# A change to a kernel

A Trainium2 kernel in raw Bass. Each change is traced through the code before it is run; then its result is given, and at the end why.

## The inputs

The reference program's inputs, by name, type and shape:

~~~text
x: float32 [16, 128, 128]
cond_1024: float32 [16, 128]
fside_BxSx3_0: float32 [16, 128, 3]
L0_cond_norm1_w: float32 [128]
L0_cond_qkv_w: float32 [384, 128]
L0_cond_q_norm_w: float32 [8]
L0_cond_k_norm_w: float32 [8]
L0_cond_proj_w: float32 [128, 128]
L0_cond_proj_b: float32 [128]
L0_cond_norm2_w: float32 [128]
L0_cond_w1: float32 [341, 128]
L0_cond_w3: float32 [341, 128]
L0_cond_w2: float32 [128, 341]
L0_cond_ada_w: float32 [768, 128]
L0_cond_ada_b: float32 [768]
L1_cond_norm_g: float32 [128]
L1_cond_norm_b: float32 [128]
L1_cond_Wq: float32 [128, 128]
L1_cond_bq: float32 [128]
L1_cond_Wk: float32 [128, 128]
L1_cond_bk: float32 [128]
L1_cond_Wv: float32 [128, 128]
L1_cond_bv: float32 [128]
L1_cond_emb_W: float32 [128, 256]
L1_cond_emb_b: float32 [256]
L1_cond_sn_g: float32 [128]
L1_cond_sn_b: float32 [128]
L1_cond_out_W: float32 [128, 128]
L1_cond_out_b: float32 [128]
~~~

## The kernel

This version passes the check below. Parts that the changes do not touch are left out, as marked.

~~~python
import math
import numpy as np
import concourse.bass as bass
from concourse import mybir
from concourse.alu_op_type import AluOpType as ALU
from contextlib import ExitStack
F32 = mybir.dt.float32
BF16 = mybir.dt.bfloat16
I32 = mybir.dt.int32
ACT = mybir.ActivationFunctionType
X_AXIS = mybir.AxisListType.X
B, T, D = 16, 128, 128
H = 16
DH = D // H
ROPE = DH // 6 * 6
AXES = ROPE // 2
# ... lines 17 to 24 stand in the diff
PAIRS = H // 2
VW = 32
EPS0, EPS1 = 1e-6, 1e-5
SCALE = DH ** -0.5
# ... lines 29 to 34 left out
A1, S1, G1, GB1, A2, S2, G2, A3, S3, GATE, GO, NMOD = range(12)
R_ADA, R_N1, R_PB, R_N2, R_NG, R_NB, R_BK, R_EB, R_SG, R_SB, R_OB, NROW = 0, 6, 7, 8, 9, 10, 11, 12, 14, 15, 16, 17
TBL = 4 * DH
LEAD = 5
def is_seq(b):
    return not isinstance(b, int) or 0 <= b < B
# ... lines 41 to 64 stand in the diff
    ctx = ExitStack()
    with ctx:
        def sb(name, shape, dt=F32):
            return ctx.enter_context(nc.sbuf_tensor(name, shape, dt))
        def sem(name):
            return ctx.enter_context(nc.semaphore(name))
# ... lines 71 to 73 left out
        blocks = sb("blocks", [128, 128])
# ... lines 75 to 93 left out
        w1T = sb("w1T", [128, FC * 128])
        w3T = sb("w3T", [128, FC * 128])
        w2T = sb("w2T", [128, FC, D])
        lin = sb("lin", [128, 3, D])
        outw = sb("outw", [128, D])
        nbb = sb("nbb", [128, 128])
        bias_qv = sb("bias_qv", [128, 2 * D])
        bias_k = sb("bias_k", [128, 1])
# ... lines 102 to 107 left out
        mods = sb("mods", [128, B, NMOD])
# ... lines 109 to 113 left out
        big = sb("big", [128, B, D])
        ms = sb("ms", [128, B])
        ry = sb("ry", [128, B])
        rt = sb("rt", [128, B])
# ... lines 118 to 140 left out
        rsum = sb("rsum", [128, H])
        o = sb("o", [128, H, DH])
# ... lines 143 to 180 stand in the diff
        ld_x = sem("ld_x")
        ld_small = sem("ld_small")
# ... lines 183 to 188 left out
        seeded = sem("seeded")
# ... lines 190 to 224 left out
        s_oT = sem("s_oT")
        s_proj = sem("s_proj")
# ... lines 227 to 245 stand in the diff
        b_y = sem("b_y")
        c_bn = sem("c_bn")
        c_ctx = sem("c_ctx")
# ... lines 249 to 260 stand in the diff
        c_qs = sem("c_qs")
        c_qsum = sem("c_qsum")
        c_qv = sem("c_qv")
        c_qvb = sem("c_qvb")
        c_qx = sem("c_qx")
        c_qxT = sem("c_qxT")
        c_qxTp = sem("c_qxTp")
        c_rstd = sem("c_rstd")
        c_xc = sem("c_xc")
        c_xs = sem("c_xs")
# ... lines 271 to 278 stand in the diff
        d_hs = sem("d_hs")
        d_op = sem("d_op")
        d_rstd = sem("d_rstd")
        d_th = sem("d_th")
        d_xc = sem("d_xc")
        d_xs = sem("d_xs")
# ... lines 285 to 291 stand in the diff
        V_ANG, V_COND = 8, 10
        block = ctx.enter_context(nc.Block())
        def rsqrt(v, sm, base, y_, s_, t_):
            n = base
            def did(ins):
                nonlocal n
                n += 1
                ins.then_inc(sm, 1)
                v.wait_ge(sm, n)
            did(nc.vector.tensor_scalar(t_.bitcast(I32), s_.bitcast(I32), 1, None, ALU.logical_shift_right))
            did(nc.vector.tensor_scalar(y_.bitcast(I32), t_.bitcast(I32), -1.0, float(MAGIC), ALU.mult, ALU.add))
            for _ in range(3):
                did(nc.vector.tensor_tensor(t_, y_, y_, ALU.mult))
# ... lines 305 to 446 stand in the diff
                v.wait_ge(sm, 1)
                q.tensor_scalar(mean[:, :], mean[:, :], 0.5, None, ALU.mult)
                q.tensor_scalar(ms[:, :], ms[:, :], 1.0 / D, EPS1, ALU.mult, ALU.add)
                q.scalar_tensor_tensor(rt[:, :], rt[:, :], 0.25, rt[:, :], ALU.mult, ALU.mult).then_inc(sm, 1)
                v.wait_ge(sm, 2)
# ... lines 452 to 606 stand in the diff
            for row, v, n in ((R_ADA, ada_b, 6), (R_N1, norm1_w, 1), (R_PB, proj_b, 1), (R_N2, norm2_w, 1),
                              (R_NG, norm_g, 1), (R_NB, norm_b, 1), (R_BK, bk, 1), (R_EB, emb_b, 2),
                              (R_SG, sn_g, 1), (R_SB, sn_b, 1), (R_OB, out_b, 1)):
                sp.dma_start(params_n[row:row + n, :], v.rearrange("(a n) -> a n", a=n)).then_inc(ld_small, 16)
            sp.dma_start(qkv_n[:, :, :], qkv_w.rearrange("(c p) f -> p c f", p=128)).then_inc(ld_qkv, 16)
            wait(sp, padded, 3)
            for w, wn in ((w1, w1_n), (w3, w3_n)):
                sp.dma_start(wn[:, 0:FC - 1, :], w[0:(FC - 1) * 128, :].rearrange("(c p) f -> p c f", p=128)).then_inc(ld_rest, 16)
                sp.dma_start(wn[0:LAST, FC - 1, :], w[(FC - 1) * 128:FFN, :]).then_inc(ld_rest, 16)
            sp.dma_start(w2_n[:, 0:FFN], w2).then_inc(ld_rest, 16)
            sp.dma_start(emb_n[:, :], emb_W).then_inc(ld_rest, 16)
            for i, w in enumerate((Wq, Wv, Wk)):
                sp.dma_start(lin_n[:, i, :], w).then_inc(ld_rest, 16)
            sp.dma_start(outw_n[:, :], out_W).then_inc(ld_rest, 16)
# ... lines 621 to 627 stand in the diff
        @block.gpsimd
        def _(g):
            q = nc.gpsimd
            q.memset(w1_n[:, FC - 1, :], 0.0).then_inc(padded, 1)
            q.memset(w3_n[:, FC - 1, :], 0.0).then_inc(padded, 1)
# ... lines 633 to 668 left out
            def step(t, p):
                b = t + 4
                if not is_seq(b):
                    return
                wait(g, s_parts, PARTS * (b - 2) + PARTS)
                g.wait_ge(s_qk, b + 1)
                f4 = rope[:, bass.ds(b, 1), :].rearrange("p a (u s d) -> p (a u) s d", u=2, s=2)
                qk4 = qk[p][:, :, :].rearrange("p (s h) d -> p s h d", s=2)
                rot4 = rot[p][:, :, :].rearrange("p (s h) d -> p s h d", s=2)
                pa4 = partner[:, :, :].rearrange("p (s h) d -> p s h d", s=2)
                q.tensor_tensor(rot4, qk4, f4[:, 0, :, :].unsqueeze(2).to_broadcast([128, 2, H, DH]), ALU.mult)
                for e in range(2):
                    last = q.tensor_tensor(pa4[:, :, :, e::2], qk4[:, :, :, 1 - e:ROPE:2],
                                           f4[:, 1, :, e:ROPE:2].unsqueeze(2).to_broadcast([128, 2, H, AXES]), ALU.mult)
                last.then_inc(s_rot, 1)
                g.wait_ge(s_rot, ROT * b + 1)
                q.tensor_tensor(rot[p][:, :, 0:ROPE], rot[p][:, :, 0:ROPE], partner[:, :, :], ALU.add).then_inc(s_rot, 1)
                g.wait_ge(s_ss, SEED * b + SEED)
                y_, s_, t_ = qv_y[p][:, :], qv_s[p][:, :], qv_t[:, :]
                for k in range(3):
                    q.tensor_tensor(t_, y_, y_, ALU.mult).then_inc(s_newton, 1)
                    g.wait_ge(s_newton, NEWT * b + 4 * k + 1)
                    q.tensor_tensor(t_, t_, s_, ALU.mult).then_inc(s_newton, 1)
                    g.wait_ge(s_newton, NEWT * b + 4 * k + 2)
                    q.tensor_tensor(t_, three_halves[:, :], t_, ALU.subtract).then_inc(s_newton, 1)
                    g.wait_ge(s_newton, NEWT * b + 4 * k + 3)
                    q.tensor_tensor(y_, y_, t_, ALU.mult).then_inc(s_newton, 1)
                    g.wait_ge(s_newton, NEWT * b + 4 * k + 4)
                g.wait_ge(s_rot, ROT * b + 2)
                q.tensor_tensor(rot[p][:, :, :], rot[p][:, :, :],
                                qv_y[p][:, :].unsqueeze(2).to_broadcast([128, 2 * H, DH]), ALU.mult).then_inc(s_rot, 1)
# ... lines 700 to 703 left out
        def _(a):
# ... lines 705 to 722 left out
            q.activation(ctanh[:, :], condT[:, :], ACT.Tanh, scale=0.5).then_inc(pv_a, 1)
            a.wait_ge(pt, P_W1)
            q.activation(w1T[:, :], bank[5][:, 0:FC * 128], ACT.Copy).then_inc(pv_a, 1)
            a.wait_ge(pt, P_W3)
            q.activation(w3T[:, :], bank[6][:, 0:FC * 128], ACT.Copy).then_inc(pv_a, 1)
# ... lines 728 to 734 stand in the diff
                def exp(c):
                    if is_seq(t):
                        a.wait_ge(s_e, NC * t + c + 1)
                        wait(a, s_o, NC * (t - 1) + c + 1)
                        q.activation(probs[c][:, :, :].rearrange("p h t -> p (h t)"), bank[E_BANK[c % 2]][:, :],
                                     ACT.Exp, scale=SCALE).then_inc(s_p, 1)
# ... lines 741 to 769 left out
                if is_seq(t + 4):
                    b = t + 4
                    q.activation(hT[q0][:, :], bank[W_BANK][:, 0:T], ACT.Identity,
                                 bias=mods[:, bass.ds(b, 1), S1:S1 + 1].rearrange("p a f -> p (a f)"),
                                 scale=mods[:, bass.ds(b, 1), A1:A1 + 1].rearrange("p a f -> p (a f)")).then_inc(s_hT, 1)
# ... lines 775 to 800 left out
                if is_seq(t - 1):
                    b = t - 1
                    q.activation(pr[:, :], bank[P_BANK][:, 0:T], ACT.Identity,
                                 bias=mods[:, bass.ds(b, 1), GB1:GB1 + 1].rearrange("p a f -> p (a f)"),
                                 scale=mods[:, bass.ds(b, 1), G1:G1 + 1].rearrange("p a f -> p (a f)")).then_inc(s_pr, 1)
# ... lines 806 to 820 left out
        def _(v):
# ... lines 822 to 828 left out
            for p in range(2):
                q.memset(parts[p][:, :, :, :].rearrange("p s h d -> p (s h d)").bitcast(F32), 0.0)
                q.memset(kT[p][:, :, :, :].rearrange("p j s t -> p (j s t)").bitcast(F32), 0.0)
                q.memset(vpad[p][:, :, :], 0.0).then_inc(seeded, 1)
            q.memset(mparts[:, :].bitcast(F32), 0.0).then_inc(seeded, 1)
# ... lines 834 to 840 stand in the diff
            did(q.tensor_scalar(turns[:, :], turns[:, :], -ROUND, None, ALU.add))
            did(q.scalar_tensor_tensor(r0, turns[:, :], -TWO_PI_A, posn[:, :], ALU.mult, ALU.add))
            did(q.scalar_tensor_tensor(r0, turns[:, :], -TWO_PI_B, r0, ALU.mult, ALU.add))
# ... lines 844 to 889 left out
            def step(t, p):
# ... lines 891 to 976 left out
                if is_seq(t - 1):
                    b = t - 1
# ... lines 979 to 985 stand in the diff
                    b = t + 1
                    v.wait_ge(s_max, NC * b + NC)
# ... lines 988 to 995 left out
        def _(e):
# ... lines 997 to 1026 left out
            for c in range(2):
                last = q.matmul(bank[4][:, c * B:(c + 1) * B], emb_n[:, c * 128:c * 128 + 128], csilu[:, :], start=True, stop=True)
# ... lines 1029 to 1035 stand in the diff
                    if not is_seq(t):
                        return
# ... lines 1038 to 1040 left out
                    for i in range(HPC):
                        h = c * HPC + i
                        dst = bank[E_BANK[c % 2]][:, i * T:(i + 1) * T]
# ... lines 1044 to 1156 left out
~~~

## The check

Each version is built for the chip and then run in the instruction-level simulator with its race detector on. The run must end, and the outputs must be finite and agree with the reference within bounds. A version can fail by a data race, a semaphore race, a deadlock, NaN or inf, wrong values, a read of memory that it has not written, or a refusal by the build. The simulator fills memory that was never written with NaN and refuses most reads of bytes that still belong to an earlier tile.

## Change 1, to the kernel above

~~~diff
--- before.py
+++ after.py
@@ -17,8 +17,10 @@
 FFN = int(2 * (4 * D) / 3)
 FC = -(-FFN // 128)
 LAST = FFN - (FC - 1) * 128
-GRP = 4
-NG = B // GRP
+UNIT = 2
+U = B // UNIT
+NG = 4
+GRP = B // NG
 SLOT = 64
 HPC = 4
 NC = H // HPC
@@ -41,24 +43,21 @@
 def wait(eng, sem, value):
     if not isinstance(value, int) or value > 0:
         eng.wait_ge(sem, value)
-def steps(eng, body):
-    first = 3
-    last = first + (B - LEAD - first) // 2 * 2
-    for t in range(-LEAD, first):
+def pipeline(eng, body, first, last, end, start):
+    last = first + (last - first) // 2 * 2
+    for t in range(start, first):
         body(t, t % 2)
     with eng.Fori(0, (last - first) // 2) as i:
         body(i * 2 + first, first % 2)
         body(i * 2 + (first + 1), (first + 1) % 2)
-    for t in range(last, B + 1):
+    for t in range(last, end):
         body(t, t % 2)
-def groups(eng, body):
-    body(0)
-    with eng.Fori(1, NG - 1) as g:
-        body(g)
-    body(NG - 1)
-def ahead(g, front):
-    if not isinstance(g, int) or g + 1 < NG:
-        front(g + 1)
+def steps(eng, body):
+    pipeline(eng, body, 3, B - LEAD, B + 1, -LEAD)
+def is_unit(u):
+    return not isinstance(u, int) or 0 <= u < U
+def units(eng, body, lead):
+    pipeline(eng, body, 2, U - lead, U, -lead)
 def dit_then_linear_attention(nc, x, cond, pos, norm1_w, qkv_w, q_norm_w, k_norm_w, proj_w, proj_b,
                               norm2_w, w1, w3, w2, ada_w, ada_b, norm_g, norm_b, Wq, bq, Wk, bk, Wv,
                               bv, emb_W, emb_b, sn_g, sn_b, out_W, out_b, out):
@@ -143,38 +142,39 @@
         oT = sb("oT", [128, T])
         pr = sb("pr", [128, T])
         x1 = sb("x1", [128, B, D])
-        gm = sb("gm", [128, GRP, 2])
-        gg = sb("gg", [128, GRP, 2])
+        def two(name, *shape):
+            return [sb(f"{name}{p}", [128, *shape]) for p in range(2)]
         rstd1 = sb("rstd1", [128, B])
-        xs4 = sb("xs4", [128, GRP, D])
-        hT4 = [sb(f"hT4{p}", [128, GRP, T]) for p in range(2)]
-        th = [sb(f"th{c}", [128, GRP * T]) for c in range(FC)]
-        yg = [sb(f"yg{c}", [128, GRP * T]) for c in range(FC)]
-        ff = [sb(f"ff{c}", [128, GRP * T]) for c in range(FC)]
-        fg = sb("fg", [128, GRP, T])
+        xs2 = two("xs2", UNIT, D)
+        hT2 = two("hT2", UNIT, T)
+        th = [sb(f"th{c}", [128, UNIT * T]) for c in range(FC)]
+        yg = [sb(f"yg{c}", [128, UNIT * T]) for c in range(FC)]
+        ff = [sb(f"ff{c}", [128, UNIT * T]) for c in range(FC)]
+        fg = sb("fg", [128, UNIT, T])
         x2 = sb("x2", [128, B, D])
         bn = sb("bn", [128, B, 6])
         mean2 = sb("mean2", [128, B])
         rstd2 = sb("rstd2", [128, B])
-        kmax = sb("kmax", [128, GRP])
-        ke = sb("ke", [128, GRP, T])
-        kx = sb("kx", [128, GRP, T])
-        kxT = sb("kxT", [128, GRP, D])
-        qvb = sb("qvb", [128, GRP, 2 * D + 2])
-        qmax = sb("qmax", [128, GRP * H])
-        qs = sb("qs", [128, GRP * H, DH])
-        qe = sb("qe", [128, GRP * H, DH])
-        qsum = sb("qsum", [128, GRP * H])
-        qrec = sb("qrec", [128, GRP * H])
-        qx = sb("qx", [128, GRP * H, DH])
-        qxT = sb("qxT", [128, GRP, T])
-        krec = sb("krec", [128, GRP])
-        cx = sb("cx", [128, GRP, D])
+        kmax = sb("kmax", [128, UNIT])
+        knb = two("knb", UNIT)
+        kx = two("kx", UNIT, T)
+        ksum = two("ksum", UNIT)
+        krec = two("krec", UNIT)
+        kxT = two("kxT", UNIT, D)
+        qvb = two("qvb", UNIT, 2 * D)
+        qmax = two("qmax", UNIT, H)
+        qs = two("qs", UNIT, H, DH)
+        qe = two("qe", UNIT, H, DH)
+        qsum = sb("qsum", [128, UNIT, H])
+        qrec = two("qrec", UNIT, H)
+        qx = two("qx", UNIT, H, DH)
+        qxT = two("qxT", UNIT, T)
+        cx = two("cx", UNIT, D)
         y = sb("y", [128, B, D])
         mean3 = sb("mean3", [128, B])
         rstd3 = sb("rstd3", [128, B])
-        hs = sb("hs", [128, GRP * T])
-        hg = sb("hg", [128, GRP, T])
+        hs = two("hs", UNIT * T)
+        hg = two("hg", UNIT, T)
         res = sb("res", [128, B, D])
         bank = [ctx.enter_context(nc.psum_tensor(f"bank{i}", [128, 512], F32)) for i in range(8)]
         S_BANK, E_BANK, STACK_BANK, P_BANK, O_BANK, W_BANK = (0, 1), (2, 3), 4, 5, 6, 7
@@ -227,19 +227,17 @@
         s_pr = sem("s_pr")
         s_prT = sem("s_prT")
         s_x1 = sem("s_x1")
+        s_bn = sem("s_bn")
         s_res = sem("s_res")
         b_bn = sem("b_bn")
         b_ff = sem("b_ff")
         b_fg = sem("b_fg")
         b_fgT = sem("b_fgT")
         b_fm = sem("b_fm")
-        b_g = sem("b_g")
-        b_gm = sem("b_gm")
+        b_gu = sem("b_gu")
         b_hT = sem("b_hT")
         b_rstd = sem("b_rstd")
-        b_sq = sem("b_sq")
         b_th = sem("b_th")
-        b_u = sem("b_u")
         b_x2 = sem("b_x2")
         b_xs = sem("b_xs")
         b_xsT = sem("b_xsT")
@@ -249,12 +247,12 @@
         c_cx = sem("c_cx")
         c_hT = sem("c_hT")
         c_k = sem("c_k")
-        c_ke = sem("c_ke")
         c_km = sem("c_km")
         c_krec = sem("c_krec")
         c_kx = sem("c_kx")
         c_kxT = sem("c_kxT")
         c_kxTp = sem("c_kxTp")
+        c_nb = sem("c_nb")
         c_qe = sem("c_qe")
         c_qmax = sem("c_qmax")
         c_qrec = sem("c_qrec")
@@ -271,8 +269,6 @@
         c_xsT = sem("c_xsT")
         c_y = sem("c_y")
         c_yp = sem("c_yp")
-        d_gg = sem("d_gg")
-        d_gm = sem("d_gm")
         d_hT = sem("d_hT")
         d_hg = sem("d_hg")
         d_hgT = sem("d_hgT")
@@ -285,7 +281,7 @@
         d_xsT = sem("d_xsT")
         N_CSILU, N_NBB, N_DONE = 10 + 2 + 11 + 1 + 10 + 2, 10 + 2 + 11 + 1 + 10 + 3, 10 + 2 + 11 + 1 + 10 + 3 + 7
         NEWT, ROT, PARTS, SEED = 12, 3, 6, 4
-        RSTEPS, LSTEPS = 13, 14
+        RSTEPS, LSTEPS = 14, 14
         N_SIN = 1
         N_SMALL, N_REST = 16 * 12, 16 * 12
         P_COND, P_ADA, P_QKV, P_MOD, P_W1, P_W3, P_W2, P_BIAS, P_EMB = range(1, 10)
@@ -305,142 +301,141 @@
                 did(nc.vector.scalar_tensor_tensor(t_, t_, -0.5, s_, ALU.mult, ALU.mult))
                 did(nc.vector.scalar_tensor_tensor(y_, t_, 1.5, y_, ALU.add, ALU.mult))
             return n
+        def pair(u):
+            return bass.ds(u * UNIT, UNIT)
+        def flat(t_):
+            return t_[:, :, :].rearrange("p u t -> p (u t)")
+        def column(u, j, col):
+            return mods[:, bass.ds(u * UNIT + j, 1), col:col + 1].rearrange("p a f -> p (a f)")
         def blocks_gpsimd(g):
             q = nc.gpsimd
             def normed(src, mean, rstd, centred, made, used):
-                def group(i):
-                    wait(g, used, i)
-                    rows = bass.ds(i * GRP, GRP)
-                    x_ = src[:, rows, :]
+                def step(t, p):
+                    u, xs_ = t, xs2[p]
+                    if not is_unit(u):
+                        return
+                    wait(g, used, u - 1)
+                    x_ = src[:, pair(u), :]
                     if mean is not None:
-                        q.tensor_tensor(xs4[:, :, :], x_, mean[:, rows].unsqueeze(2).to_broadcast([128, GRP, D]),
+                        q.tensor_tensor(xs_[:, :, :], x_, mean[:, pair(u)].unsqueeze(2).to_broadcast([128, UNIT, D]),
                                         ALU.subtract).then_inc(centred, 1)
-                        g.wait_ge(centred, i + 1)
-                        x_ = xs4[:, :, :]
-                    q.tensor_tensor(xs4[:, :, :], x_, rstd[:, rows].unsqueeze(2).to_broadcast([128, GRP, D]),
+                        g.wait_ge(centred, u + 1)
+                        x_ = xs_[:, :, :]
+                    q.tensor_tensor(xs_[:, :, :], x_, rstd[:, pair(u)].unsqueeze(2).to_broadcast([128, UNIT, D]),
                                     ALU.mult).then_inc(made, 1)
-                return group
+                return step
             g.wait_ge(b_rstd, RSTEPS)
-            groups(g, normed(x1, None, rstd1, None, b_xs, b_xsT))
-            def query(i):
-                def bc(v_):
-                    return v_[:, :].unsqueeze(2).to_broadcast([128, GRP * H, DH])
-                g.wait_ge(c_qmax, i + 1)
-                for j in range(GRP):
-                    last = q.tensor_tensor(qs[:, j * H:(j + 1) * H, :], qvb[:, j, 0:D].rearrange("p (h d) -> p h d", d=DH),
-                                           qmax[:, j * H:(j + 1) * H].unsqueeze(2).to_broadcast([128, H, DH]), ALU.subtract)
-                last.then_inc(c_qs, 1)
-                ahead(i, c_front)
-                g.wait_ge(c_qrec, i + 1)
-                wait(g, c_qxT, i)
-                q.tensor_tensor(qx[:, :, :], qe[:, :, :], bc(qrec), ALU.mult).then_inc(c_qx, 1)
+            units(g, normed(x1, None, rstd1, None, b_xs, b_xsT), 0)
+            c_normed = normed(x2, mean2, rstd2, c_xc, c_xs, c_xsT)
+            def c_step(t, p):
+                p1 = 1 - p
+                c_normed(t + 3, p1)
+                if is_unit(t + 1):
+                    u = t + 1
+                    g.wait_ge(c_qmax, u + 1)
+                    wait(g, c_qe, u - 1)
+                    q.tensor_tensor(qs[p1][:, :, :, :], qvb[p1][:, :, 0:D].rearrange("p u (h d) -> p u h d", d=DH),
+                                    qmax[p1][:, :, :].unsqueeze(3).to_broadcast([128, UNIT, H, DH]), ALU.subtract).then_inc(c_qs, 1)
+                if is_unit(t):
+                    g.wait_ge(c_qrec, t + 1)
+                    wait(g, c_qxTp, t - 1)
+                    q.tensor_tensor(qx[p][:, :, :, :], qe[p][:, :, :, :],
+                                    qrec[p][:, :, :].unsqueeze(3).to_broadcast([128, UNIT, H, DH]), ALU.mult).then_inc(c_qx, 1)
             g.wait_ge(c_rstd, LSTEPS)
-            c_front = normed(x2, mean2, rstd2, c_xc, c_xs, c_xsT)
-            c_front(0)
-            groups(g, query)
+            units(g, c_step, 3)
             g.wait_ge(d_rstd, LSTEPS)
-            groups(g, normed(y, mean3, rstd3, d_xc, d_xs, d_xsT))
+            units(g, normed(y, mean3, rstd3, d_xc, d_xs, d_xsT), 0)
         def blocks_scalar(a):
             q = nc.scalar
-            def flat(t_):
-                return t_[:, :, :].rearrange("p g t -> p (g t)")
-            a.wait_ge(s_x1, B)
-            q.activation(big[:, :, :], x1[:, :, :], ACT.Square).then_inc(b_sq, 1)
-            def b_front(g):
-                a.wait_ge(b_xsT, g + 1)
-                a.wait_ge(b_gm, g + 1)
-                for j in range(GRP):
-                    last = q.activation(hT4[0][:, j, :], bank[0][:, j * T:(j + 1) * T], ACT.Identity,
-                                        bias=gm[:, j, 1:2], scale=gm[:, j, 0:1])
-                last.then_inc(b_hT, 1)
-            def b_body(g):
-                for c in range(FC):
-                    a.wait_ge(b_g, FC * g + c + 1)
-                    wait(a, b_y, FC * (g - 1) + c + 1)
-                    q.activation(th[c][:, :], bank[1 + c][:, :], ACT.Tanh, scale=0.5).then_inc(b_th, 1)
-                ahead(g, b_front)
-            b_front(0)
-            groups(a, b_body)
-            def c_front(g):
-                a.wait_ge(c_xsT, g + 1)
-                q.activation(flat(hT4[1]), bank[0][:, :], ACT.Copy).then_inc(c_hT, 1)
-            def c_body(g):
-                a.wait_ge(c_ke, g + 1)
-                wait(a, c_kxTp, g)
-                q.activation(flat(kx), flat(ke), ACT.Exp).then_inc(c_kx, 1)
-                ahead(g, c_front)
-                a.wait_ge(c_kxTp, g + 1)
-                wait(a, c_ctx, g)
-                q.activation(flat(kxT), bank[4][:, :], ACT.Copy).then_inc(c_kxT, 1)
-                a.wait_ge(c_qs, g + 1)
-                wait(a, c_qx, g)
-                q.activation(flat(qe), flat(qs), ACT.Exp).then_inc(c_qe, 1)
-                a.wait_ge(c_qxTp, g + 1)
-                wait(a, c_yp, g)
-                q.activation(flat(qxT), bank[1][:, :], ACT.Copy).then_inc(c_qxT, 1)
-            c_front(0)
-            groups(a, c_body)
-            def d_front(g):
-                a.wait_ge(d_xsT, g + 1)
-                a.wait_ge(d_gm, g + 1)
-                wait(a, d_hs, g)
-                for j in range(GRP):
-                    last = q.activation(hT4[0][:, j, :], bank[0][:, j * T:(j + 1) * T], ACT.Identity,
-                                        bias=gm[:, j, 1:2], scale=gm[:, j, 0:1])
-                last.then_inc(d_hT, 1)
-                a.wait_ge(d_hT, g + 1)
-                q.activation(th[0][:, :], flat(hT4[0]), ACT.Tanh, scale=0.5).then_inc(d_th, 1)
-            def d_body(g):
-                a.wait_ge(d_op, g + 1)
-                a.wait_ge(d_gg, g + 1)
-                wait(a, d_hgT, g)
-                for j in range(GRP):
-                    last = q.activation(hg[:, j, :], bank[1][:, j * T:(j + 1) * T], ACT.Identity,
-                                        bias=gg[:, j, 1:2], scale=gg[:, j, 0:1])
-                last.then_inc(d_hg, 1)
-                ahead(g, d_front)
-            d_front(0)
-            groups(a, d_body)
+            def modulated(u, p, sm):
+                for j in range(UNIT):
+                    last = q.activation(hT2[p][:, j, :], bank[0][:, j * T:(j + 1) * T], ACT.Identity,
+                                        bias=column(u, j, S2 if sm is b_hT else S3), scale=column(u, j, A2 if sm is b_hT else A3))
+                last.then_inc(sm, 1)
+            def b_step(t, p):
+                def tanh(c):
+                    u = t + 1
+                    if is_unit(u):
+                        a.wait_ge(b_gu, FC * u + c + 1)
+                        wait(a, b_y, FC * (u - 1) + c + 1)
+                        q.activation(th[c][:, :], bank[1 + c][:, 0:UNIT * T], ACT.Tanh, scale=0.5).then_inc(b_th, 1)
+                if is_unit(t + 2):
+                    a.wait_ge(b_xsT, t + 3)
+                    wait(a, b_gu, FC * (t + 1))
+                tanh(0)
+                if is_unit(t + 2):
+                    modulated(t + 2, p, b_hT)
+                tanh(1)
+                tanh(2)
+            units(a, b_step, 2)
+            def c_step(t, p):
+                p1 = 1 - p
+                if is_unit(t + 1):
+                    u = t + 1
+                    a.wait_ge(c_nb, u + 1)
+                    wait(a, c_kxTp, u - 1)
+                    wait(a, c_krec, u - 1)
+                    for j in range(UNIT):
+                        last = q.activation(kx[p1][:, j, :], bank[1][:, j * T:(j + 1) * T], ACT.Exp,
+                                            bias=knb[p1][:, j:j + 1], accum_out=ksum[p1][:, j:j + 1])
+                    last.then_inc(c_kx, 1)
+                    a.wait_ge(c_qs, u + 1)
+                    wait(a, c_qx, u - 1)
+                    q.activation(qe[p1][:, :, :, :].rearrange("p u h d -> p (u h d)"),
+                                 qs[p1][:, :, :, :].rearrange("p u h d -> p (u h d)"), ACT.Exp).then_inc(c_qe, 1)
+                if is_unit(t):
+                    a.wait_ge(c_qxTp, t + 1)
+                    wait(a, c_yp, t - 1)
+                    q.activation(flat(qxT[p]), bank[6][:, 0:UNIT * D], ACT.Copy).then_inc(c_qxT, 1)
+                if is_unit(t + 1):
+                    u = t + 1
+                    a.wait_ge(c_kxTp, u + 1)
+                    wait(a, c_ctx, u - 1)
+                    q.activation(flat(kxT[p1]), bank[4][:, 0:UNIT * D], ACT.Copy).then_inc(c_kxT, 1)
+                if is_unit(t):
+                    a.wait_ge(c_yp, t + 1)
+                if is_unit(t + 3):
+                    u = t + 3
+                    a.wait_ge(c_xsT, u + 1)
+                    wait(a, c_k, u - 1)
+                    q.activation(flat(hT2[p1]), bank[0][:, 0:UNIT * T], ACT.Copy).then_inc(c_hT, 1)
+                if is_unit(t):
+                    q.activation(y[:, pair(t), :], bank[7][:, 0:UNIT * D].rearrange("p (u f) -> p u f", f=D), ACT.Copy).then_inc(c_y, 1)
+            units(a, c_step, 3)
+            def d_step(t, p):
+                p1 = 1 - p
+                if is_unit(t):
+                    a.wait_ge(d_op, t + 1)
+                    wait(a, d_hgT, t - 1)
+                if is_unit(t + 2):
+                    a.wait_ge(d_xsT, t + 3)
+                    wait(a, d_hs, t + 1)
+                if is_unit(t + 1):
+                    a.wait_ge(d_hT, t + 2)
+                    q.activation(th[p1][:, :], flat(hT2[p1]), ACT.Tanh, scale=0.5).then_inc(d_th, 1)
+                if is_unit(t):
+                    for j in range(UNIT):
+                        last = q.activation(hg[p][:, j, :], bank[1][:, j * T:(j + 1) * T], ACT.Identity,
+                                            bias=column(t, j, GO), scale=column(t, j, GATE))
+                    last.then_inc(d_hg, 1)
+                if is_unit(t + 2):
+                    modulated(t + 2, p, d_hT)
+            units(a, d_step, 2)
         def blocks_vector(v):
             q = nc.vector
-            def stage(dst, col, n, g, sm):
-                q.tensor_scalar(dst[:, :, :], mods[:, bass.ds(g * GRP, GRP), col:col + n], 1.0, None, ALU.mult).then_inc(sm, 1)
-            v.wait_ge(b_sq, 1)
-            q.tensor_reduce(ms[:, :], big[:, :, :], X_AXIS, ALU.add).then_inc(b_rstd, 1)
+            me, mo, de, do = bn[:, :, 1], bn[:, :, 4], bn[:, :, 2], bn[:, :, 5]
+            v.wait_ge(s_bn, B)
+            q.tensor_tensor(rt[:, :], me, me, ALU.mult)
+            q.tensor_tensor(ry[:, :], mo, mo, ALU.mult)
+            q.tensor_tensor(ms[:, :], de, do, ALU.add).then_inc(b_rstd, 1)
             v.wait_ge(b_rstd, 1)
+            q.tensor_tensor(rt[:, :], rt[:, :], ry[:, :], ALU.add)
             q.tensor_scalar(ms[:, :], ms[:, :], 1.0 / D, EPS0, ALU.mult, ALU.add).then_inc(b_rstd, 1)
             v.wait_ge(b_rstd, 2)
-            assert rsqrt(v, b_rstd, 2, rstd1[:, :], ms[:, :], rt[:, :]) == RSTEPS
-            def b_body(g):
-                for c in range(FC):
-                    v.wait_ge(b_th, FC * g + c + 1)
-                    if c == 0:
-                        wait(v, b_x2, g)
-                    q.scalar_tensor_tensor(yg[c][:, :], th[c][:, :], 1.0, bank[1 + c][:, :], ALU.add, ALU.mult).then_inc(b_y, 1)
-                    if c == 0 and not (isinstance(g, int) and g == 0):
-                        moments(g - 1, lambda j: x2[:, bass.ds((g - 1) * GRP + j, 1), :].rearrange("p a f -> p (a f)")).then_inc(b_bn, 1)
-                    v.wait_ge(b_y, FC * g + c + 1)
-                    v.wait_ge(b_u, FC * g + c + 1)
-                    if c == 0:
-                        wait(v, b_fm, g)
-                    q.tensor_tensor(ff[c][:, :], bank[4 + c][:, :], yg[c][:, :], ALU.mult).then_inc(b_ff, 1)
-                def next_gm(i):
-                    v.wait_ge(b_hT, i)
-                    stage(gm, A2, 2, i, b_gm)
-                ahead(g, next_gm)
-                rows = bass.ds(g * GRP, GRP)
-                v.wait_ge(b_fm, g + 1)
-                wait(v, b_fgT, g)
-                b7 = bank[7][:, :].rearrange("p (g t) -> p g t", t=T)
-                q.tensor_tensor(fg[:, :, :], b7, mods[:, rows, G2:G2 + 1].to_broadcast([128, GRP, T]), ALU.mult).then_inc(b_fg, 1)
-                v.wait_ge(b_fgT, g + 1)
-                q.tensor_tensor(x2[:, rows, :], b7, x1[:, rows, :], ALU.add).then_inc(b_x2, 1)
-            def moments(g, src):
-                for j in range(GRP):
-                    last = q.bn_stats(bn[:, bass.ds(g * GRP + j, 1), :].rearrange("p a s -> p (a s)"), src(j))
-                return last
+            q.scalar_tensor_tensor(ms[:, :], rt[:, :], 0.5, ms[:, :], ALU.mult, ALU.add).then_inc(b_rstd, 1)
+            v.wait_ge(b_rstd, 3)
+            assert rsqrt(v, b_rstd, 3, rstd1[:, :], ms[:, :], rt[:, :]) == RSTEPS
             def std(mean, rstd, sm):
-                me, mo, de, do = bn[:, :, 1], bn[:, :, 4], bn[:, :, 2], bn[:, :, 5]
                 q.tensor_tensor(mean[:, :], me, mo, ALU.add)
                 q.tensor_tensor(rt[:, :], me, mo, ALU.subtract)
                 q.tensor_tensor(ms[:, :], de, do, ALU.add).then_inc(sm, 1)
@@ -452,155 +447,207 @@
                 q.tensor_tensor(ms[:, :], ms[:, :], rt[:, :], ALU.add).then_inc(sm, 1)
                 v.wait_ge(sm, 3)
                 assert rsqrt(v, sm, 3, rstd[:, :], ms[:, :], rt[:, :]) == LSTEPS
-            stage(gm, A2, 2, 0, b_gm)
-            groups(v, b_body)
-            v.wait_ge(b_x2, NG)
-            moments(NG - 1, lambda j: x2[:, (NG - 1) * GRP + j, :]).then_inc(b_bn, 1)
-            v.wait_ge(b_bn, NG)
+            def moments(u, src, sm):
+                for j in range(UNIT):
+                    last = q.bn_stats(bn[:, bass.ds(u * UNIT + j, 1), :].rearrange("p a s -> p (a s)"), src(j))
+                last.then_inc(sm, 1)
+            def b_step(t, p):
+                def gate(c):
+                    u = t + 1
+                    if is_unit(u):
+                        v.wait_ge(b_th, FC * u + c + 1)
+                        q.scalar_tensor_tensor(yg[c][:, :], th[c][:, :], 1.0, bank[1 + c][:, 0:UNIT * T], ALU.add,
+                                               ALU.mult).then_inc(b_y, 1)
+                def gated(c):
+                    u = t + 1
+                    if is_unit(u):
+                        v.wait_ge(b_y, FC * u + c + 1)
+                        wait(v, b_fm, u)
+                        q.tensor_tensor(ff[c][:, :], bank[1 + c][:, UNIT * T:], yg[c][:, :], ALU.mult).then_inc(b_ff, 1)
+                if is_unit(t):
+                    v.wait_ge(b_fm, t + 1)
+                    wait(v, b_fgT, t)
+                    q.tensor_tensor(fg[:, :, :], bank[4][:, 0:UNIT * T].rearrange("p (u t) -> p u t", t=T),
+                                    mods[:, pair(t), G2:G2 + 1].to_broadcast([128, UNIT, T]), ALU.mult).then_inc(b_fg, 1)
+                gate(0)
+                gated(0)
+                gate(1)
+                gated(1)
+                gate(2)
+                if is_unit(t):
+                    v.wait_ge(b_fgT, t + 1)
+                    q.tensor_tensor(x2[:, pair(t), :], bank[5][:, 0:UNIT * D].rearrange("p (u f) -> p u f", f=D),
+                                    x1[:, pair(t), :], ALU.add).then_inc(b_x2, 1)
+                    v.wait_ge(b_x2, t + 1)
+                gated(2)
+                if is_unit(t):
+                    moments(t, lambda j: x2[:, bass.ds(t * UNIT + j, 1), :].rearrange("p a f -> p (a f)"), b_bn)
+            units(v, b_step, 2)
+            v.wait_ge(b_bn, U)
             std(mean2, rstd2, c_rstd)
-            def c_body(g):
-                b1 = bank[1][:, :].rearrange("p (g t) -> p g t", t=T)
-                v.wait_ge(c_k, g + 1)
-                q.tensor_reduce(kmax[:, :], b1, X_AXIS, ALU.max).then_inc(c_km, 1)
-                v.wait_ge(c_km, 2 * g + 1)
-                q.tensor_scalar(kmax[:, :], kmax[:, :], bias_k[:, 0:1], None, ALU.add).then_inc(c_km, 1)
-                v.wait_ge(c_km, 2 * g + 2)
-                wait(v, c_kx, g)
-                q.scalar_tensor_tensor(ke[:, :, :], b1, bias_k[:, 0:1], kmax[:, :].unsqueeze(2).to_broadcast([128, GRP, T]),
-                                       ALU.add, ALU.subtract).then_inc(c_ke, 1)
-                v.wait_ge(c_qv, g + 1)
-                wait(v, c_ctx, g)
-                wait(v, c_qs, g)
-                for k in range(2):
-                    last = q.tensor_tensor(qvb[:, 2 * k:2 * k + 2, 0:2 * D],
-                                           bank[2 + k][:, :].rearrange("p (g f) -> p g f", f=2 * D),
-                                           bias_qv[:, :].unsqueeze(1).to_broadcast([128, 2, 2 * D]), ALU.add)
-                last.then_inc(c_qvb, 1)
-                v.wait_ge(c_qvb, g + 1)
-                for j in range(GRP):
-                    last = q.tensor_reduce(qmax[:, j * H:(j + 1) * H], qvb[:, j, 0:D].rearrange("p (h d) -> p h d", d=DH),
-                                           X_AXIS, ALU.max)
-                last.then_inc(c_qmax, 1)
-                v.wait_ge(c_qe, g + 1)
-                q.tensor_reduce(qsum[:, :], qe[:, :, :], X_AXIS, ALU.add).then_inc(c_qsum, 1)
-                v.wait_ge(c_qsum, g + 1)
-                wait(v, c_qx, g)
-                q.reciprocal(qrec[:, :], qsum[:, :]).then_inc(c_qrec, 1)
-                v.wait_ge(c_ctx, g + 1)
-                for k in range(2):
-                    last = q.reciprocal(krec[:, 2 * k:2 * k + 2],
-                                        bank[5 + k][:, 0:2 * (D + 1)].rearrange("p (g f) -> p g f", f=D + 1)[:, :, D])
-                last.then_inc(c_krec, 1)
-                v.wait_ge(c_krec, g + 1)
-                wait(v, c_yp, g)
-                for j in range(GRP):
-                    at = j % 2 * (D + 1)
-                    last = q.scalar_tensor_tensor(cx[:, j, :], bank[5 + j // 2][:, at:at + D], krec[:, j:j + 1],
-                                                  blocks[:, :], ALU.mult, ALU.mult)
-                last.then_inc(c_cx, 1)
-                v.wait_ge(c_yp, g + 1)
-                q.tensor_scalar(y[:, bass.ds(g * GRP, GRP), :], bank[7][:, :].rearrange("p (g f) -> p g f", f=D),
-                                1.0, None, ALU.mult).then_inc(c_y, 1)
-                moments(g, lambda j: bank[7][:, j * D:(j + 1) * D]).then_inc(c_bn, 1)
-            groups(v, c_body)
-            v.wait_ge(c_bn, NG)
+            def c_step(t, p):
+                p1 = 1 - p
+                if is_unit(t):
+                    v.wait_ge(c_ctx, t + 1)
+                    v.wait_ge(c_krec, t + 1)
+                    wait(v, c_yp, t - 1)
+                    for j in range(UNIT):
+                        last = q.scalar_tensor_tensor(cx[p][:, j, :], bank[5][:, j * D:(j + 1) * D], krec[p][:, j:j + 1],
+                                                      blocks[:, :], ALU.mult, ALU.mult)
+                    last.then_inc(c_cx, 1)
+                if is_unit(t + 2):
+                    u = t + 2
+                    v.wait_ge(c_qv, u + 1)
+                    wait(v, c_ctx, u - 1)
+                    wait(v, c_qs, u - 1)
+                    q.tensor_tensor(qvb[p][:, :, :], bank[2 + p][:, :].rearrange("p (u f) -> p u f", f=2 * D),
+                                    bias_qv[:, :].unsqueeze(1).to_broadcast([128, UNIT, 2 * D]), ALU.add).then_inc(c_qvb, 1)
+                if is_unit(t + 1):
+                    v.wait_ge(c_qe, t + 2)
+                    q.tensor_reduce(qsum[:, :, :], qe[p1][:, :, :, :], X_AXIS, ALU.add).then_inc(c_qsum, 1)
+                if is_unit(t + 2):
+                    u = t + 2
+                    v.wait_ge(c_qvb, u + 1)
+                    q.tensor_reduce(qmax[p][:, :, :], qvb[p][:, :, 0:D].rearrange("p u (h d) -> p u h d", d=DH),
+                                    X_AXIS, ALU.max).then_inc(c_qmax, 1)
+                    v.wait_ge(c_k, u + 1)
+                    q.tensor_reduce(kmax[:, :], bank[1][:, 0:UNIT * T].rearrange("p (u t) -> p u t", t=T),
+                                    X_AXIS, ALU.max, negate=True).then_inc(c_km, 1)
+                if is_unit(t + 1):
+                    u = t + 1
+                    v.wait_ge(c_qsum, u + 1)
+                    wait(v, c_qx, u - 1)
+                    q.reciprocal(qrec[p1][:, :, :].rearrange("p u h -> p (u h)"),
+                                 qsum[:, :, :].rearrange("p u h -> p (u h)")).then_inc(c_qrec, 1)
+                    v.wait_ge(c_kx, u + 1)
+                    q.reciprocal(krec[p1][:, :], ksum[p1][:, :]).then_inc(c_krec, 1)
+                if is_unit(t):
+                    v.wait_ge(c_yp, t + 1)
+                if is_unit(t + 2):
+                    u = t + 2
+                    v.wait_ge(c_km, u + 1)
+                    wait(v, c_kx, u - 1)
+                    q.tensor_scalar(knb[p][:, :], kmax[:, :], bias_k[:, 0:1], bias_k[:, 0:1], ALU.subtract, ALU.add).then_inc(c_nb, 1)
+                if is_unit(t):
+                    moments(t, lambda j: bank[7][:, j * D:(j + 1) * D], c_bn)
+            units(v, c_step, 3)
+            v.wait_ge(c_bn, U)
             std(mean3, rstd3, d_rstd)
-            def d_body(g):
-                v.wait_ge(d_th, g + 1)
-                wait(v, d_op, g)
-                q.scalar_tensor_tensor(hs[:, :], th[0][:, :], 1.0, hT4[0][:, :, :].rearrange("p g t -> p (g t)"),
-                                       ALU.add, ALU.mult).then_inc(d_hs, 1)
-                wait(v, d_hg, g)
-                stage(gg, GATE, 2, g, d_gg)
-                def next_gm(i):
-                    v.wait_ge(d_hT, i)
-                    stage(gm, A3, 2, i, d_gm)
-                ahead(g, next_gm)
-                rows = bass.ds(g * GRP, GRP)
-                v.wait_ge(d_hgT, g + 1)
-                q.tensor_tensor(res[:, rows, :], bank[2][:, :].rearrange("p (g f) -> p g f", f=D), x2[:, rows, :],
-                                ALU.add).then_inc(s_res, 1)
-            stage(gm, A3, 2, 0, d_gm)
-            groups(v, d_body)
+            def d_step(t, p):
+                p1 = 1 - p
+                if is_unit(t + 1):
+                    u = t + 1
+                    v.wait_ge(d_th, u + 1)
+                    wait(v, d_op, u - 1)
+                    q.scalar_tensor_tensor(hs[p1][:, :], th[p1][:, :], 1.0, flat(hT2[p1]), ALU.add, ALU.mult).then_inc(d_hs, 1)
+                if is_unit(t):
+                    v.wait_ge(d_hgT, t + 1)
+                    q.tensor_tensor(res[:, pair(t), :], bank[2][:, 0:UNIT * D].rearrange("p (u f) -> p u f", f=D),
+                                    x2[:, pair(t), :], ALU.add).then_inc(s_res, 1)
+            units(v, d_step, 2)
         def blocks_tensor(e):
             q = nc.tensor
-            def four(dst, src, sm):
-                for j in range(GRP):
+            def turned(dst, src, sm):
+                for j in range(UNIT):
                     last = q.transpose(dst[:, j * 128:(j + 1) * 128], src(j), ident[:, :])
                 last.then_inc(sm, 1)
-            def b_front(g):
-                e.wait_ge(b_xs, g + 1)
-                wait(e, b_hT, g)
-                four(bank[0], lambda j: xs4[:, j, :], b_xsT)
-            def b_body(g):
-                h = hT4[0][:, :, :].rearrange("p g t -> p (g t)")
-                e.wait_ge(b_hT, g + 1)
-                for c in range(FC):
-                    wait(e, b_y, FC * (g - 1) + c + 1)
-                    q.matmul(bank[1 + c][:, :], w1T[:, c * 128:c * 128 + 128], h, start=True, stop=True).then_inc(b_g, 1)
-                    wait(e, b_ff, FC * (g - 1) + c + 1)
-                    q.matmul(bank[4 + c][:, :], w3T[:, c * 128:c * 128 + 128], h, start=True, stop=True).then_inc(b_u, 1)
-                ahead(g, b_front)
-                wait(e, b_x2, g)
-                for c in range(FC):
-                    e.wait_ge(b_ff, FC * g + c + 1)
-                    last = q.matmul(bank[7][:, :], w2T[:, c, :], ff[c][:, :], start=c == 0, stop=c == FC - 1)
-                last.then_inc(b_fm, 1)
-                e.wait_ge(b_fg, g + 1)
-                four(bank[7], lambda j: fg[:, j, :], b_fgT)
+            def b_step(t, p):
+                def hidden(c):
+                    u = t + 1
+                    if is_unit(u):
+                        if c == 0:
+                            e.wait_ge(b_hT, u + 1)
+                        wait(e, b_ff, FC * (u - 1) + c + 1)
+                        q.matmul(bank[1 + c][:, 0:UNIT * T], w1T[:, c * 128:c * 128 + 128], flat(hT2[1 - p]), start=True, stop=True)
+                        q.matmul(bank[1 + c][:, UNIT * T:], w3T[:, c * 128:c * 128 + 128], flat(hT2[1 - p]), start=True,
+                                 stop=True).then_inc(b_gu, 1)
+                def back(c):
+                    if is_unit(t):
+                        e.wait_ge(b_ff, FC * t + c + 1)
+                        if c == 0:
+                            wait(e, b_fg, t)
+                        last = q.matmul(bank[4][:, 0:UNIT * T], w2T[:, c, :], ff[c][:, :], start=c == 0, stop=c == FC - 1)
+                        if c == FC - 1:
+                            last.then_inc(b_fm, 1)
+                back(0)
+                hidden(0)
+                if is_unit(t + 2):
+                    e.wait_ge(b_xs, t + 3)
+                    wait(e, b_hT, t + 2)
+                    turned(bank[0], lambda j: xs2[p][:, j, :], b_xsT)
+                back(1)
+                back(2)
+                hidden(1)
+                hidden(2)
+                if is_unit(t):
+                    e.wait_ge(b_fg, t + 1)
+                    wait(e, b_x2, t)
+                    turned(bank[5], lambda j: fg[:, j, :], b_fgT)
             e.wait_ge(s_x1, B)
-            b_front(0)
-            groups(e, b_body)
-            def c_front(g):
-                e.wait_ge(c_xs, g + 1)
-                wait(e, c_hT, g)
-                four(bank[0], lambda j: xs4[:, j, :], c_xsT)
-            def c_body(g):
-                e.wait_ge(c_hT, g + 1)
-                wait(e, c_qxT, g)
-                q.matmul(bank[1][:, :], lin[:, 2, :], hT4[1][:, :, :].rearrange("p g t -> p (g t)"), start=True, stop=True).then_inc(c_k, 1)
-                wait(e, c_qvb, g)
-                for j in range(GRP):
-                    last = q.matmul(bank[2 + j // 2][:, j % 2 * 2 * D:(j % 2 + 1) * 2 * D], hT4[1][:, j, :],
-                                    lin[:, 0:2, :].rearrange("p c f -> p (c f)"), start=True, stop=True)
-                last.then_inc(c_qv, 1)
-                ahead(g, c_front)
-                e.wait_ge(c_kx, g + 1)
-                wait(e, c_kxT, g)
-                four(bank[4], lambda j: kx[:, j, :], c_kxTp)
-                e.wait_ge(c_kxT, g + 1)
-                e.wait_ge(c_qvb, g + 1)
-                wait(e, c_cx, g)
-                for j in range(GRP):
-                    at = j % 2 * (D + 1)
-                    last = q.matmul(bank[5 + j // 2][:, at:at + D + 1], kxT[:, j, :], qvb[:, j, D:2 * D + 1], start=True, stop=True)
-                last.then_inc(c_ctx, 1)
-                e.wait_ge(c_qx, g + 1)
-                four(bank[1], lambda j: qx[:, j * H:(j + 1) * H, :].rearrange("p h d -> p (h d)"), c_qxTp)
-                e.wait_ge(c_qxT, g + 1)
-                e.wait_ge(c_cx, g + 1)
-                wait(e, c_bn, g)
-                for j in range(GRP):
-                    last = q.matmul(bank[7][:, j * D:(j + 1) * D], qxT[:, j, :], cx[:, j, :], start=True, stop=True)
-                last.then_inc(c_yp, 1)
-            e.wait_ge(b_x2, NG)
-            c_front(0)
-            groups(e, c_body)
-            def d_front(g):
-                e.wait_ge(d_xs, g + 1)
-                wait(e, d_hT, g)
-                four(bank[0], lambda j: xs4[:, j, :], d_xsT)
-            def d_body(g):
-                e.wait_ge(d_hs, g + 1)
-                wait(e, d_hg, g)
-                q.matmul(bank[1][:, :], outw[:, :], hs[:, :], start=True, stop=True).then_inc(d_op, 1)
-                ahead(g, d_front)
-                e.wait_ge(d_hg, g + 1)
-                wait(e, s_res, g)
-                four(bank[2], lambda j: hg[:, j, :], d_hgT)
-            e.wait_ge(c_y, NG)
-            d_front(0)
-            groups(e, d_body)
+            units(e, b_step, 2)
+            def c_step(t, p):
+                p1 = 1 - p
+                if is_unit(t):
+                    e.wait_ge(c_kxT, t + 1)
+                    e.wait_ge(c_qvb, t + 1)
+                    wait(e, c_cx, t)
+                    for j in range(UNIT):
+                        last = q.matmul(bank[5][:, j * D:(j + 1) * D], kxT[p][:, j, :], qvb[p][:, j, D:2 * D], start=True, stop=True)
+                    last.then_inc(c_ctx, 1)
+                if is_unit(t + 2):
+                    u = t + 2
+                    e.wait_ge(c_hT, u + 1)
+                    wait(e, c_qvb, u - 1)
+                    for j in range(UNIT):
+                        last = q.matmul(bank[2 + p][:, j * 2 * D:(j + 1) * 2 * D], hT2[p][:, j, :],
+                                        lin[:, 0:2, :].rearrange("p c f -> p (c f)"), start=True, stop=True)
+                    last.then_inc(c_qv, 1)
+                if is_unit(t + 3):
+                    u = t + 3
+                    e.wait_ge(c_xs, u + 1)
+                    wait(e, c_hT, u)
+                    turned(bank[0], lambda j: xs2[p1][:, j, :], c_xsT)
+                if is_unit(t):
+                    e.wait_ge(c_qx, t + 1)
+                    wait(e, c_qxT, t)
+                    turned(bank[6], lambda j: qx[p][:, j, :, :].rearrange("p h d -> p (h d)"), c_qxTp)
+                if is_unit(t + 1):
+                    u = t + 1
+                    e.wait_ge(c_kx, u + 1)
+                    wait(e, c_kxT, u)
+                    turned(bank[4], lambda j: kx[p1][:, j, :], c_kxTp)
+                if is_unit(t + 2):
+                    u = t + 2
+                    wait(e, c_kx, u)
+                    q.matmul(bank[1][:, 0:UNIT * T], lin[:, 2, :], flat(hT2[p]), start=True, stop=True).then_inc(c_k, 1)
+                if is_unit(t):
+                    e.wait_ge(c_qxT, t + 1)
+                    e.wait_ge(c_cx, t + 1)
+                    wait(e, c_y, t)
+                    wait(e, c_bn, t)
+                    for j in range(UNIT):
+                        last = q.matmul(bank[7][:, j * D:(j + 1) * D], qxT[p][:, j, :], cx[p][:, j, :], start=True, stop=True)
+                    last.then_inc(c_yp, 1)
+            e.wait_ge(b_x2, U)
+            units(e, c_step, 3)
+            def d_step(t, p):
+                p1 = 1 - p
+                if is_unit(t + 2):
+                    e.wait_ge(d_xs, t + 3)
+                    wait(e, d_hT, t + 2)
+                    turned(bank[0], lambda j: xs2[p][:, j, :], d_xsT)
+                if is_unit(t + 1):
+                    u = t + 1
+                    e.wait_ge(d_hs, u + 1)
+                    wait(e, d_hg, u)
+                    q.matmul(bank[1][:, 0:UNIT * T], outw[:, :], hs[p1][:, :], start=True, stop=True).then_inc(d_op, 1)
+                if is_unit(t):
+                    e.wait_ge(d_hg, t + 1)
+                    wait(e, s_res, t)
+                    turned(bank[2], lambda j: hg[p][:, j, :], d_hgT)
+            e.wait_ge(c_y, U)
+            e.wait_ge(c_bn, U)
+            units(e, d_step, 2)
         @block.sync
         def _(sp):
             sp.dma_start(cond_n[:, :], cond).then_inc(ld_small, 16)
@@ -621,7 +668,7 @@
             sp.dma_start(bqv[:, 0:D], bq.rearrange("(a n) -> a n", a=1)).then_inc(ld_rest, 16)
             sp.dma_start(bqv[:, D:2 * D], bv.rearrange("(a n) -> a n", a=1)).then_inc(ld_rest, 16)
             with sp.Fori(0, NG) as g:
-                sp.wait_ge(s_res, g + 1)
+                sp.wait_ge(s_res, (g + 1) * (GRP // UNIT))
                 sp.dma_start(out[bass.ds(g * GRP, GRP), :, :].rearrange("b t f -> t b f"),
                              res[:, bass.ds(g * GRP, GRP), :]).then_inc(stored, 16)
             sp.wait_ge(stored, 16 * NG)
@@ -728,7 +775,7 @@
             a.wait_ge(pt, P_W2)
             q.activation(w2T[:, :, :].rearrange("p c f -> p (c f)"), bank[7][:, 0:FC * 128], ACT.Copy, scale=0.5).then_inc(pv_a, 1)
             q.activation(outw[:, :], outw_n[:, :], ACT.Copy, scale=0.5).then_inc(pv_a, 1)
-            a.wait_ge(seeded, 6)
+            a.wait_ge(seeded, 5)
             a.wait_ge(pv_v, N_DONE)
             def step(t, p):
                 q1, q0 = (p + 1) % 2, p
@@ -834,7 +881,6 @@
             v.wait_ge(seeded, 3)
             for p in range(2):
                 q.memset(vpad[p][:, :, DH:DH + 1], 1.0).then_inc(seeded, 1)
-            q.memset(qvb[:, :, 2 * D:], 1.0).then_inc(seeded, 1)
             v.wait_ge(ld_pos, 48)
             r0, r1 = ang[:, 0, :], ang[:, 1, :]
             did(q.tensor_scalar(turns[:, :], posn[:, :], 1.0 / (2 * math.pi), ROUND, ALU.mult, ALU.add))
@@ -979,7 +1025,12 @@
                     v.wait_ge(s_prT, b + 1)
                     q.tensor_tensor(x1[:, bass.ds(b, 1), :].rearrange("p a f -> p (a f)"), bank[P_BANK][:, 0:D],
                                     xin[:, bass.ds(b, 1), :].rearrange("p a f -> p (a f)"), ALU.add).then_inc(s_x1, 1)
+                if is_seq(t - 1):
+                    v.wait_ge(s_x1, t)
                 seed(1)
+                if is_seq(t - 1):
+                    q.bn_stats(bn[:, bass.ds(t - 1, 1), :].rearrange("p a s -> p (a s)"),
+                               x1[:, bass.ds(t - 1, 1), :].rearrange("p a f -> p (a f)")).then_inc(s_bn, 1)
                 rowmax(3)
                 seed(2)
                 if is_seq(t + 1):
@@ -1029,7 +1080,7 @@
             last.then_inc(pt, 1)
             e.wait_ge(pv_v, N_DONE)
             e.wait_ge(pv_a, 10)
-            e.wait_ge(seeded, 6)
+            e.wait_ge(seeded, 5)
             def step(t, p):
                 q0, q1 = p, (p + 1) % 2
                 def weighted(c):
~~~

### Trace

1. The diff, in order.
   - Constants: UNIT=2, U=8, NG=4, GRP=4.
   - `pipeline`/`units` replace `groups`/`ahead`.
   - Buffers: xs2, hT2, knb, kx, ksum, krec, kxT, qvb, qmax, qs, qe, qrec, qx, qxT, cx, hs and hg are doubled at unit size; gm, gg, ke go.
   - Semaphores: s_bn, b_gu, c_nb added; b_g, b_u, b_gm, b_sq, c_ke, d_gm, d_gg removed; RSTEPS becomes 14.
   - blocks_gpsimd, scalar, vector and tensor are rewritten over banks 0-7.
   - The store waits on `(g + 1) * (GRP // UNIT)`.
   - `seeded` target becomes 5; the qvb ones column goes.
   - `bn_stats` of x1 joins the attention step.

2. Loop bounds. Lead 2: `pipeline(eng, body, 2, 6, 8, -2)` gives t=-2..1, a loop over 2..5, then 6,7. Lead 3: last = 2+(5-2)//2*2 = 4, so the loop covers 2,3, with t+3 at most 6. Lead 0: 0,1, then 2..7. Symbolic t makes `is_unit` true only where t+lead ≤ 7. Parity holds, since -3%2 = 1.

3. Counts. `seeded`: two vpad memsets, one mparts and two ones columns make 5. `rsqrt` adds 2+9 = 11, so base 3 gives 14 for RSTEPS and LSTEPS. The store needs s_res 2,4,6,8 from eight units. `s_bn` rises once for each of 16 sequences (t-1 = 0..15, the attention loop ending at t=16), meeting `v.wait_ge(s_bn, B)`. The read of x1 in `bn_stats` follows `v.wait_ge(s_x1, t)`, which is b+1.

4. The new mean of squares: (de+do)/D + EPS0 + 0.5(me²+mo²). That is E[x²] from the two half statistics. The last ops are separated by waits on b_rstd 1, 2 and 3, each carried by the latest instruction of the queue. Values agree.

5. Phase b. Are th, ff and hT2 reused safely? th[c] waits `FC * (u - 1) + c + 1` of b_y, the previous unit's gate. FC is 3 (FFN=341). ff[c] waits b_fm u. hT2[p] for unit t+2 waits `b_gu` 3(t+1), all hidden matmuls through unit t. Bank 1+c holds both products; scalar reads after b_gu, vector after b_th, and PE rewrites after b_ff. The second `start=True` in that bank clears bits, not data, as the Trainium skill's PSUM page states, and nothing accumulates there. Bank 4 waits b_fg; bank 5 waits b_x2; bank 0 waits b_hT.
   Cycle check at t=0: back(0..2) of unit 0 need gated results from step -1; hidden(0) of unit 1 needs b_ff 1; xsT(2) needs b_hT 2. Vector's fg(0) needs only the backs, and x2 needs fgT after hidden(2), whose b_ff 3 is from step -1. No cycle.

6. Phase c start. t=-3: xs(0), xsT(0), hT(0). t=-2: xs(1), qv(0), xsT(1), k(0), qvb(0), qmax(0), kmax(0), knb(0), hT(1). t=-1: kx(0) waits c_nb 1; qs(0) waits c_qmax 1; qe(0); kxTp(0) waits c_kx 1; k(1) waits c_kx 1; hT(2) waits c_xsT 3 and c_k 1. All are issued upstream without circularity.
   Middle, t=2: ctx(2) needs kxT(2) from step 1; qx(2) needs qrec(2) from step 1; qxTp(2), kxTp(3) after kx(3), k(4), then yp(2) needing qxT(2) and cx(2). Scalar waits c_yp 3 only after it has issued kxT(3). At t=7 only ctx, qxTp, yp, cx, qx and the copies remain. No hang.

7. Phase c reuse. kx[p1] waits c_kxTp u-1, ksum waits c_krec u-1, knb waits c_kx u-1, and qs waits c_qe u-1. qe waits c_qx u-1, which follows c_qrec and therefore qsum's read. qvb waits c_ctx and c_qs, the latter also covering qmax. qx waits c_qxTp t-1, cx and qxT wait c_yp t-1. Bank 1: k(u) waits c_kx u, so both kmax and Exp have read it. Banks 2/3 wait c_qvb u-1. Single-buffered kmax and qsum are rewritten by the engine that last read them, kmax after its wait on c_k u+1, which follows c_kx u and c_nb u, and qsum after its wait on c_krec u, whose reciprocal is issued after qsum's last read.

8. Is the softmax right? `negate=True` gives -max; `(-max - bk) + bk` is -max, so Exp(k - max) matches, as the bias cancels. ksum sums over tokens per feature, which is what the ones column gave on the feature partition. The accumulator output is a ScalarE feature in the Trainium skill's ScalarE page. fp32 throughout.

9. y is now written by scalar (`c_y`), while gpsimd's d phase waits only `d_rstd`, which follows c_bn. Is unit 7's y unordered? PE's yp(7) waits c_y 7, so c_yp 8, c_bn 8 and d_rstd cover units 0..6. Gpsimd's unit 7 first waits d_xsT 6, and PE issues d_xsT only after `e.wait_ge(c_y, U)`. So every read of y is ordered, unit 7 by way of d_xsT.

10. Bank 7 has two readers: scalar's copy to y and vector's `moments`, both after c_yp t+1, with nothing between them. No bytes are written, and PE waits both `c_y` t and `c_bn` t before rewriting, so there is no stale data. The Trainium skill's PSUM page does list a ScalarE read with a VectorE read of one bank and quadrant as a collision on the chip. Whether the check's detector counts a read against a read is not settled by the printed lines, so this stays open as the one real exposure.

11. Phase d. hT2[p] waits d_hs t+1; th[p1] of unit u needs hs(u-2): d_hs t+1 covers it, and at t=6 d_op 7 does. hg waits d_hgT t-1, hs waits d_op u-1, bank 1 waits d_hg u, bank 2 waits s_res t. At t=0 scalar's d_op 1 comes from PE step -1. Columns are A3/S3 and GATE/GO, same roles as before. No cycle.

12. Phase borders: PE waits b_x2 8, then c_y 8 and c_bn 8, before bank 0 changes phase. Gpsimd's xs2 is covered by c_rstd and d_rstd. mods is read by scalar after `pv_v` N_DONE. qvb's removed column has no reader, since the slice is now `D:2 * D`. SBUF shrinks in total.

13. Forecast: waits, counts and formulas close. The riskiest new access is gpsimd's read of y, closed by `e.wait_ge(c_y, U)` ahead of d_xsT. The remaining doubt is the unordered pair of reads of bank 7, which would show as a bank conflict. A pass is the likelier result.

Verdict before the run: it passes the check (chance of passing: 67 in 100).

### Result

The version failed with a data race.

~~~text
PsumBankConflict: PSUM bank conflict (core 0): DVE READ(bank7) and the earlier Activation READ(bank7) both use PSUM bank 7, partitions 0-31, and nothing orders them: the earlier instruction is Activation instruction #345 and engine DVE is only synchronized with Activation instructions through #342.
Prior Instruction I-1604 : ACT Activation out=[dt.float32@y_set:[[2048, 128], [1, 256]]] in=[dt.float32@bank7_set:[[512, 128], [1, 256]], 0, 1, 0] func=ActivationFunctionType.Copy  update:S[c_y]++1
Current Instruction I-3060 : DVE BNStats out=[dt.float32@bn_set:[[96, 128], [1, 6]]] in=[dt.float32@bank7_set:[[512, 128], [1, 128]]] 
~~~

## Trying a fix

Step 10 left this open: the prior read, Activation #345 with S[c_y]++, is `c_step`'s copy into `y`; the DVE BNStats is `moments`. The new split of readers lacks an order. A wait on `c_y` before `moments` supplies it; no other printed bank shows the slip.

~~~diff
--- before.py
+++ after.py
@@ -530,4 +530,5 @@
                     q.tensor_scalar(knb[p][:, :], kmax[:, :], bias_k[:, 0:1], bias_k[:, 0:1], ALU.subtract, ALU.add).then_inc(c_nb, 1)
                 if is_unit(t):
+                    v.wait_ge(c_y, t + 1)
                     moments(t, lambda j: bank[7][:, j * D:(j + 1) * D], c_bn)
             units(v, c_step, 3)
~~~

`c_y` at t + 1 means the copy of unit t is done, so the two reads of bank 7 no longer overlap; the next copy follows `c_yp`, which PE raises only after `c_bn`. Before its copy, scalar needs only vector work issued ahead of `moments`, so no cycle arises. The store and phase d counts are unchanged. What remains is a fault in the later steps or phase d, which the run had not reached. Chance of passing: 86 in 100.

The patched version passed the check.

The run confirms the one added wait: the two reads of bank 7 are now ordered, and the version passes, though the patched version was not run on a chip. It cures the fault. It gives up the overlap of the two reads, and `moments` now also stands behind scalar's `c_hT` copy of unit t + 3. PE's `wait(e, c_y, t)` is now implied by its `c_bn` wait. A wait on `c_bn` ahead of scalar's copy would order the pair the other way.

## Why change 1 failed

The deciding rule is exclusive use of a PSUM bank's quadrant by one engine at a time, reads included; the simulator's message and the Trainium skill's PSUM page agree on it. A shared `c_yp` wait releases both readers together, and PE's waits guard only the next overwrite. Before the change vector did both reads, the `y` copy and then `moments`, in one queue.

A chip would be exposed too: the page measured this pairing raising `PSUM_COLLISION`.

The trace in hindsight. Step 10 found the exact pair, saw "nothing between them", then left it open, and step 13 forecast a pass. The printed check lists a data race without naming bank conflicts, and the trace took that as room for doubt. But the PSUM page, cited in that same step, counts reads against reads, and the printed `c_yp` waits on both engines, with no `c_y` wait on vector, gave the rest.

"No bytes are written ... so there is no stale data" also misleads: the page says that colliding reads mostly return wrong data. Step 6 says that at t=7 only a list of work remains, but the list leaves out `moments` of unit 7, the second reader of bank 7. Step 13's "waits, counts and formulas close" is false of the waits, which leave the two readers of bank 7 unordered. Step 13 ranked gpsimd's read of `y` as the riskiest access, although step 9 had closed it through `e.wait_ge(c_y, U)`. With the patched version `d_rstd` covers unit 7's copy as well, since the last `moments` waits for it.

Deciding counts that hold are those of step 3: `seeded` 5 and RSTEPS 3 + 11 = 14.

To carry over. When a change leaves two accesses to the same bank and quadrant of PSUM on different engines, reads included, check that semaphore waits order the two with each other. For two readers, a shared producer wait and a guard on the next overwrite do not.
